# A change to a kernel

A Trainium2 kernel in raw Bass. Each change is traced through the code before it is run; then its result is given, and at the end why.

## The inputs

From the reference program:

~~~python
kernel_name = 'mk_hybrid_d1_jaxref_r8_6d8276'
~~~

The reference program's inputs, by name, type and shape:

~~~text
L0_attn_a_x: float32 [4, 1024, 256]
L0_attn_a_W_rvk: float32 [768, 256]
L0_attn_a_W_out: float32 [256, 256]
L0_attn_a_time_decay: float32 [256]
L0_attn_a_time_first: float32 [256]
L0_attn_b_wq: float32 [256, 256]
L0_attn_b_bq: float32 [256]
L0_attn_b_wk: float32 [256, 256]
L0_attn_b_bk: float32 [256]
L0_attn_b_wv: float32 [256, 256]
L0_attn_b_bv: float32 [256]
L0_attn_b_wg: float32 [256, 256]
L0_attn_b_bg: float32 [256]
L0_attn_b_wo: float32 [256, 256]
L0_attn_b_bo: float32 [256]
L0_attn_b_gn_w: float32 [256]
L0_attn_b_gn_b: float32 [256]
L0_attn_b_gamma: float32 [16]
L0_ffn_router_w: float32 [256, 64]
L0_ffn_router_bias: float32 [64]
L0_ffn_wg: float32 [64, 256, 64]
L0_ffn_wu: float32 [64, 256, 64]
L0_ffn_wd: float32 [64, 64, 256]
L0_ffn_swg: float32 [2, 256, 256]
L0_ffn_swu: float32 [2, 256, 256]
L0_ffn_swd: float32 [2, 256, 256]
~~~

## The kernel

This version passes the check below. Parts that the changes do not touch are left out, as marked.

~~~python
from contextlib import ExitStack
import concourse.bass as bass
from concourse import mybir
P = 128
F32 = mybir.dt.float32
BF16 = mybir.dt.bfloat16
I32 = mybir.dt.int32
U32 = mybir.dt.uint32
ALU = mybir.AluOpType
ACT = mybir.ActivationFunctionType
AX_X = mybir.AxisListType.X
EPS = 1e-5
class Arena:
    def __init__(self, tensor, floats):
        self.tensor, self.floats, self.at = tensor, floats, 0
    def take(self, *shape, at=None):
        n = 1
        for s in shape:
            n *= s
        start = self.at if at is None else at
        assert start + n <= self.floats, (start, n, self.floats)
        if at is None:
            self.at += n
        piece = self.tensor[:, start:start + n]
        if len(shape) == 2:
            piece = piece.rearrange("p (a b) -> p a b", a=shape[0])
        if len(shape) == 3:
            piece = piece.rearrange("p (a b c) -> p a b c", a=shape[0], b=shape[1])
        if len(shape) == 4:
            piece = piece.rearrange("p (a b c d) -> p a b c d", a=shape[0], b=shape[1], c=shape[2])
        return piece
# ... lines 32 to 42 left out
class Chain:
    def __init__(self, engine, sem, per_turn=0, turn=0, before=0):
        self.engine, self.sem, self.n = engine, sem, 0
        self.base = per_turn * turn + before
    def step(self, instruction):
        self.n += 1
        instruction.then_inc(self.sem, 1)
    def settled(self):
        self.engine.wait_ge(self.sem, self.base + self.n)
    def link(self, instruction):
        self.step(instruction)
        self.settled()
def one_tile(ap, t):
    names = " ".join("abc"[:len(ap.shape) - 2])
    return ap[(slice(None), bass.ds(t, 1)) + (slice(None),) * (len(ap.shape) - 2)].rearrange(
        f"p o {names} -> p (o {names.split()[0]}) {' '.join(names.split()[1:])}")
def time_mix(nc, k, x, w_rvk, w_out, time_decay, time_first):
# ... lines 60 to 63 left out
    BLK = N // P
    HALVES = B * T // N
    UNITS = HALVES * CH
    RING = 4
    R_MIN = 36.0
    assert T == 2 * N and CH == 2 and BLK == 4 and 2 * C == N
    arena = k.arena
    arena.at = 0
# ... lines 72 to 75 left out
    first = arena.take(CH)
# ... lines 77 to 104 left out
    with ExitStack() as ctx:
        sem = Sems(nc, ctx, "mix")
# ... lines 107 to 109 left out
        def sums(engine, steps, n):
            b, h, c = place(n)
            i, before = n % RING, slice(h * N, (h + 1) * N)
# ... lines 113 to 131 left out
        def _(act):
# ... lines 133 to 139 left out
            steps = Chain(act, sem("exp_steps"))
# ... lines 141 to 253 left out
        def _(pool):
            k.make_constants(pool)
            pool.wait_ge(k.const_made, k.CONSTS)
            steps = Chain(pool, sem("pool_steps"))
# ... lines 258 to 274 left out
        def _(dve):
# ... lines 276 to 282 left out
            steps = Chain(dve, sem("steps"))
            def leads():
# ... lines 285 to 288 left out
                steps.link(dve.tensor_tensor(lead, first, decay, ALU.subtract))
# ... lines 290 to 313 left out
            def differences(n):
                _, h, c = place(n)
                before, after = slice(h * N, (h + 1) * N), slice(h * N + 1, (h + 1) * N + 1)
                pk = rkv[n % 2][0]
                dve.wait_ge(sem("k_ready"), n + 1)
                steps.link(dve.tensor_tensor_scan(o[:, c, after], fall[:, c:c + 1].to_broadcast([P, N]), pk[:, :],
                                                  o[:, c, h * N:h * N + 1], ALU.add, ALU.max))
                dve.scalar_tensor_tensor(delta[:, n % RING, :], pk[:, :], decay[:, c:c + 1], o[:, c, before],
                                         ALU.add, ALU.subtract).then_inc(sem("k_free"), 1)
            def states(n):
                b, h, c = place(n)
                i, after, start = n % RING, slice(h * N + 1, (h + 1) * N + 1), slice(h * N, h * N + 1)
# ... lines 326 to 330 left out
                dve.wait_ge(sem("steps"), steps.n - 1)
# ... lines 332 to 367 left out
class Slots:
    TAIL = 8
    NOWHERE = 32768
    def __init__(self, nc, tokens, width, experts, choices):
        self.tiles = tokens * choices // P + experts
        self.pairs = tokens * choices
# ... lines 374 to 380 stand in the diff
        self.k, self.sem, self.ring, self.transfers, self.first = k, sem, ring, transfers, first
        self.G, self.K = ring.shape[1], ring.shape[2]
    def free(self, engine, t):
        if t - self.first >= self.G:
            engine.wait_ge(self.sem("added"), 2 * self.K * ((t - self.first - self.G) // 2 + 1))
    def gather(self, pool, t, apart=False):
        self.free(pool, t)
        for i in range(self.K):
            before = self.K * (t - self.first) + i - 2
            if apart and before >= 0:
                turn, place = divmod(before // self.K, self.G)
                pool.wait_ge(self.sem(f"in{(self.first + place) % self.G}_{i % 2}"),
                             16 * (self.K // 2 * turn + before % self.K // 2 + 1))
            pool.indirect_dma_start(out=self.ring[:, t % self.G, i, :], in_=self.k.slots.y, out_offset=None,
                                    in_offset=bass.IndirectOffsetOnAxis(ap=self.k.slot[:, t, i:i + 1], axis=0))\
# ... lines 396 to 402 stand in the diff
            self.add_part(dve, pair, turn, place, i)
    def add_part(self, dve, pair, turn, place, i):
        k = self.k
        for j in range(2):
            if i == 0:
                for parity in range(min(self.transfers, 2)):
# ... lines 409 to 413 left out
            weight = k.gate[:, bass.ds(2 * pair + j, 1), i:i + 1].rearrange("p o i -> p (o i)")
            dve.scalar_tensor_tensor(tile, self.ring[:, place + j, i, :], weight, tile, ALU.mult, ALU.add)\
                .then_inc(self.sem("added"), 1)
    def add_tile(self, dve, t, turn, place):
        k = self.k
        tile = one_tile(k.res, t)
        for i in range(self.K):
# ... lines 421 to 425 left out
            weight = k.gate[:, bass.ds(t, 1), i:i + 1].rearrange("p o i -> p (o i)")
            dve.scalar_tensor_tensor(tile, self.ring[:, place, i, :], weight, tile, ALU.mult, ALU.add)\
                .then_inc(self.sem("added"), 1)
    def settled(self, dve, pairs):
        dve.wait_ge(self.sem("added"), 2 * self.K * (pairs - self.first // 2))
def experts(nc, k, phase, turn, scatters, early, sum_tiles, router_w, router_bias, w_gu, w_d, sw_gu, sw_d, out=None, first=None):
    NT, D = k.res.shape[1], k.res.shape[2]
    E = router_w.shape[1]
    F = w_d.shape[1]
    K = 4
    KH = D // P
    BLK = 4
    N = BLK * P
    NB = NT // BLK
    SH = sw_d.shape[0] // P
    NX = k.slots.tiles
    slots = k.slots
    x_slots = slots.x
    FB = early
    FFN_LATER = range(FB, NB)
    W = x_slots.shape[1]
    arena = k.arena
    arena.at = 0
    TRING, LRING, HRING = 4, 3, SH + 2
    xn = arena.take(NT, W)
# ... lines 451 to 463 left out
    wd = arena.take(E, D, at=0)
    arena.at = E * D
    wgu = arena.take(KH, E, 2 * F)
    slot, gate = k.slot, k.gate
    expert_row = arena.take(NX).bitcast(I32)
# ... lines 469 to 474 left out
    over = arena.take(E).bitcast(I32)
    rows = arena.take(2, E).bitcast(I32)
    fresh = arena.take(E)
    since = arena.take(E)
# ... lines 479 to 483 left out
    within = arena.take(BLK * K).bitcast(I32)
    odd = arena.take(BLK * K).bitcast(I32)
    gate_max = arena.take(NT)
    gate_sum = arena.take(NT)
    tile_no = arena.take(2)
    tile_expert = arena.take(2)
    tile_expert_i = arena.take(2).bitcast(I32)
# ... lines 491 to 501 left out
    rest = arena.take(NT, K).bitcast(I32)
    assert arena.at <= (first.TOP if first else k.ZERO_AT - 8 * k.LEAD)
    arena.at = at_experts
    XRING, XTRING, YRING, RING = (8, 2, 4, 8) if scatters else (5, 3, 4, 8)
    HTRING = 3 if scatters else 4
    xin = arena.take(XRING, 2, W)
    xt = arena.take(XTRING, 2 * KH * P)
    weights = arena.take(3, 2, KH, 2 * F)
    sig = arena.take(2, 2 * P)
    ht = arena.take(HTRING, 2 * P)
# ... lines 512 to 521 stand in the diff
    if sum_tiles:
        arena.at = 0
        chosen_y = arena.take(G, K, D)
        late_sgu = arena.take(KH, 2 * SH * P)
        late_sd = arena.take(SH, D)
        late_xn = arena.take(max(len(FFN_LATER), 1), BLK, D)
        late_xnt = arena.take(2, KH * N).rearrange("p r (h n) -> p r h n", n=N)
# ... lines 529 to 531 left out
        assert arena.at <= E * D + 2 * KH * E * F
    if first:
        ends, count, rows = first.ends, first.count, first.rows
        place_of, rows_of, shift = first.place_of, first.rows_of, first.shift
    SEEN = first.SEEN if first else 0
    DONE = first.ROUTED if first else 0
    SENT = first.SENT if first else 0
    LEAD = 0 if first else k.LEAD
    order = [DONE] + list(range(DONE)) + list(range(DONE + 1, NB))
# ... lines 541 to 544 left out
    assert NB - AHEAD < FB <= NB
    with ExitStack() as ctx:
        sem = Sems(nc, ctx, phase)
# ... lines 548 to 563 left out
        handed = {"slots": sem("slots_handed"), "y": sem("y_handed")}
# ... lines 565 to 569 left out
        def route_sync(sp):
            sp.dma_start(rw, router_w.rearrange("(h p) n -> p h n", p=P)).then_inc(sem("rw"), 16)
            sp.dma_start(bias, router_bias.rearrange("(o e) -> o e", o=1).to_broadcast([P, E])).then_inc(sem("bias"), 16)
# ... lines 573 to 575 left out
            def load_down(first, end):
                sp.dma_start(wd[0:F, first:end], w_d[first:end].rearrange("e f d -> f e d")).then_inc(k.wd_in, 16)
            assert XN_END % D == 0 and SGU_END % D == 0
            for n in range(NB):
                if n == NB - 2:
                    sp.wait_ge(sem("tile_expert"), 1)
                    sp.dma_start(slots.expert.rearrange("(p j) -> p j", j=2), tile_expert_i[0:NX // 2])\
                        .then_inc(sem("expert_out"), 16)
                    sp.wait_ge(sem("expert_out"), 16)
                    sp.dma_start(expert_row[0:1], slots.expert.rearrange("(o n) -> o n", o=1)).then_inc(sem("expert_in"), 16)
                if n == NB - 1:
                    sp.wait_ge(sem("gu_full"), SH * FB)
# ... lines 588 to 590 left out
                if n < NB - 1:
# ... lines 592 to 594 left out
                    load_down(BLK * n * W // D, BLK * (n + 1) * W // D)
            sp.wait_ge(sem("expert_in"), 16)
            sp.wait_ge(sem("wgu"), 16)
            hand_over(sp, "slots")
        def route_tensor(pe):
# ... lines 600 to 680 left out
            for n in range(FB):
# ... lines 682 to 688 left out
                if n + 1 < FB:
# ... lines 690 to 693 left out
                if n + 1 < FB:
# ... lines 695 to 701 left out
            pe.wait_ge(sem("gu_full"), SH * FB)
            pe.wait_ge(sem("down_full"), 2 * FB)
            hand_over(pe, "slots")
        def route_scalar(act):
# ... lines 706 to 714 left out
            def keep_transposes(n, h):
                act.wait_ge(sem("tp_full"), KH * turn_of[n] + h + 1)
                if n >= TRING:
                    if n - TRING < FB:
# ... lines 719 to 760 left out
            for n in range(FB):
# ... lines 762 to 768 left out
                if n + 1 < FB:
# ... lines 770 to 772 left out
                if n + 1 < FB:
# ... lines 774 to 777 left out
            act.wait_ge(sem("gates_shifted"), 1)
            act.activation(gate, gate, ACT.Exp).then_inc(sem("gate_exps"), 1)
# ... lines 780 to 782 left out
            act.wait_ge(sem("sg_ready"), SH * FB)
            act.wait_ge(sem("gate_exps"), 1)
            hand_over(act, "slots")
        def route_gpsimd(pool):
            pool.iota(tile_no[0:NX // 2], [[P, 2]], base=0, channel_multiplier=2 * P,
                      allow_small_or_imprecise_dtypes=True).then_inc(sem("tables"), 1)
            powers = Chain(pool, sem("power_steps"))
            columns = Chain(pool, sem("column_steps"))
            def power(first, end):
                pool.wait_ge(sem("var_ready"), end)
                powers.link(pool.tensor_tensor(rstd[:, first:end], rstd[:, first:end],
                                               k.minus_half[:, 0:BLK * (end - first)].rearrange("p (n j) -> p n j", j=BLK),
                                               ALU.pow))
                pool.tensor_tensor(offset[:, first:end], offset[:, first:end], rstd[:, first:end], ALU.mult)\
                    .then_inc(sem("moments_ready"), end - first)
            if scatters:
                def number_pairs():
                    return pool.iota(xn[:, BLK * DONE:, D + K:D + 2 * K], [[K * P, NT - BLK * DONE], [1, K]],
                                     base=K * P * BLK * DONE - slots.NOWHERE, channel_multiplier=K,
                                     allow_small_or_imprecise_dtypes=True)
            else:
                pool.memset(xn[:, :, D:W], 0.0).then_inc(sem("tables"), 1)
# ... lines 805 to 812 left out
            for n in range(SENT, NB):
                pool.wait_ge(sem("xn_done"), BLK * (n + 1))
                pool.wait_ge(sem("slots_ready"), n + 2 if n else 1)
                for j in range(BLK):
# ... lines 817 to 825 left out
                    for i in range(K):
                        column = slot[:, t, i:i + 1]
                        last_term = (first.rest[:, t - BLK:t - BLK + 1, i] if n < DONE else rest[:, t, i:i + 1])
                        columns.link(pool.tensor_tensor(column, column, last_term, ALU.add))
                        pool.indirect_dma_start(out=x_slots, in_=xn[:, t, :], in_offset=None,
                                                out_offset=bass.IndirectOffsetOnAxis(ap=slot[:, t, i:i + 1], axis=0))\
# ... lines 832 to 837 left out
            hand_over(pool, "slots")
        def route_vector(dve):
            steps = Chain(dve, sem("steps"))
# ... lines 841 to 850 left out
            def choose(n):
# ... lines 852 to 857 left out
                steps.link(dve.tensor_tensor(biased, lg[:, :, :], bias.unsqueeze(1).to_broadcast([P, BLK, E]), ALU.add))
# ... lines 859 to 867 left out
                steps.link(dve.tensor_tensor(by_choice,
                                             k.iota64[:, 0:E].unsqueeze(1).unsqueeze(1).to_broadcast([P, BLK, K, E]),
                                             choice.unsqueeze(3).to_broadcast([P, BLK, K, E]), ALU.is_equal))
# ... lines 871 to 874 left out
            def slots_of(n):
# ... lines 876 to 881 left out
                else:
                    steps.step(dve.tensor_tensor(place, ranks[:, 0:BLK, :], place_of.unsqueeze(1).to_broadcast(over_tiles),
# ... lines 884 to 886 left out
                steps.link(dve.tensor_scalar(over, count[:, now], float(P - 1), None, ALU.add))
                steps.link(dve.tensor_scalar(rows[:, now], over, -P, None, ALU.bitwise_and))
                if n == 0:
                    steps.link(dve.tensor_tensor_scan(ends[:, n], k.ones_f[:, 0:E], rows[:, now], 0.0, ALU.mult, ALU.add))
                    steps.link(dve.tensor_tensor(shift, ends[:, n], rows[:, now], ALU.subtract))
                    steps.link(dve.tensor_tensor(place, place, shift.unsqueeze(1).to_broadcast(over_tiles), ALU.add))
                else:
                    steps.link(dve.tensor_tensor(fresh, rows[:, now], rows[:, old], ALU.subtract))
                    steps.link(dve.tensor_tensor_scan(ends[:, n], k.ones_f[:, 0:E], fresh, ends[:, n - 1, E - 1:E],
                                                      ALU.mult, ALU.add))
                    steps.step(dve.tensor_tensor(newer, place, rows_of.unsqueeze(1).to_broadcast(over_tiles), ALU.is_ge))
                    steps.link(dve.tensor_tensor(since, ends[:, n], rows[:, now], ALU.subtract))
                    steps.link(dve.tensor_tensor(moved, since, shift, ALU.subtract))
                    steps.link(dve.tensor_tensor(newer, newer, moved.unsqueeze(1).to_broadcast(over_tiles), ALU.mult))
                    steps.link(dve.tensor_tensor(place, place, newer, ALU.add))
                by_choice = hot[n % LRING].rearrange("p (t i) e -> p t i e", i=K)
                for tiles in ((slice(0, BLK // 2), slice(BLK // 2, BLK)) if n == 0 else (slice(0, BLK),)):
                    count_of = tiles.stop - tiles.start
                    cells = slice(K * tiles.start, K * tiles.stop)
                    steps.link(dve.tensor_tensor(picked[:, cells].rearrange("p (t i) e -> p t i e", i=K), by_choice[:, tiles],
                                                 place[:, tiles].unsqueeze(2).to_broadcast([P, count_of, K, E]), ALU.mult))
                    steps.link(dve.tensor_reduce(slot_f[:, cells], picked[:, cells], AX_X, ALU.add))
                    here = slice(BLK * n + tiles.start, BLK * n + tiles.stop)
# ... lines 910 to 914 left out
                    steps.link(dve.scalar_tensor_tensor(rest_here, odd[:, cells], float(1 - P), within[:, cells],
# ... lines 916 to 921 left out
                steps.link(dve.tensor_tensor(rows_of, rows[:, now], shift, ALU.add))
            def pick_gates(n):
                by_choice = hot[n % LRING].rearrange("p (t i) e -> p t i e", i=K)
                dve.wait_ge(sem("lg_copied"), n + 1)
                steps.link(dve.tensor_tensor(picked.rearrange("p (t i) e -> p t i e", i=K), by_choice,
                                             logit[n % LRING].unsqueeze(2).to_broadcast([P, BLK, K, E]), ALU.mult))
                steps.link(dve.tensor_reduce(gate[:, BLK * n:BLK * (n + 1), :].rearrange("p t i -> p (t i)"), picked,
                                             AX_X, ALU.add))
# ... lines 930 to 932 left out
                dve.wait_ge(sem("sg_ready"), q + 1)
                if q >= HRING:
                    dve.wait_ge(sem("down_full"), 2 * ((q - HRING) // SH + 1))
                dve.tensor_tensor(sht[:, q % HRING, :], sg[:, q % 2, :], up_ps[q % 2][:, :], ALU.mult)\
                    .then_inc(sem("sht_ready"), 1)
            def add_down(n, half):
# ... lines 939 to 944 stand in the diff
                every_end = ends.rearrange("p n e -> p (n e)")
                dve.wait_ge(sem("tables"), 1)
                for j in range(2):
                    steps.link(dve.tensor_scalar(passed, every_end[0:HALF], tile_no[0:HALF, j:j + 1], None, ALU.is_le))
                    steps.link(dve.tensor_reduce(tile_expert[0:HALF, j:j + 1], passed, AX_X, ALU.add))
                steps.link(dve.tensor_copy(tile_expert_i[0:HALF], tile_expert[0:HALF]))
# ... lines 951 to 986 left out
            for n in range(FB):
                a = n + AHEAD
                if n:
                    add_down(n - 1, 1)
                multiply(n, 2)
                if a <= NB:
                    pick_gates(a - 1)
# ... lines 994 to 999 stand in the diff
                if n + 1 < FB:
                    multiply(n + 1, 1)
                if a < NB:
# ... lines 1003 to 1016 stand in the diff
        def exp_sem(name):
            return sem("exp_" + name)
        xt_ps, h_ps, y_ps = narrow[0:2], narrow[2:4], wide
        x_v = x_slots.rearrange("(s p t) d -> s p t d", p=P, t=2)
        y_v = slots.y.rearrange("(s p t) d -> s p t d", p=P, t=2)
        NP = NX // 2
        HIDDEN, DOWN = 2, 4
        Y_LANDED = 32 if scatters else 16
# ... lines 1025 to 1032 left out
        def copy_weights(engine, expert, n, j):
            return engine.tensor_copy(weights[:, n % 3, j], wgu[:, :, bass.ds(expert, 1), :].rearrange("p h o n -> p h (o n)"))
        def down_of(expert):
            return wd[0:F, bass.ds(expert, 1), :].rearrange("p o n -> p (o n)")
        def experts_sync(sp):
            def load(n):
                if n >= XRING:
                    sp.wait_ge(exp_sem("xt_full"), n - XRING + 1)
                    if scatters:
                        sp.wait_ge(exp_sem("targets"), (n - XRING) // 2 + 1)
                sp.dma_start(xin[:, n % XRING], x_v[n]).then_inc(exp_sem(f"x_in{n % XRING}"), 16)
            def store(n):
# ... lines 1045 to 1059 stand in the diff
            else:
                for s in range(NP + DOWN):
                    if s + XRING < NP:
                        load(s + XRING)
                    if s >= DOWN:
                        store(s - DOWN)
                for at in range(YRING):
                    sp.wait_ge(exp_sem(f"y_out{at}"), Y_LANDED * NP // YRING)
            hand_over(sp, "y")
        def experts_tensor(pe):
            def transposes(n):
                pe.wait_ge(exp_sem(f"x_in{n % XRING}"), 16 * (n // XRING + 1))
                if n >= 2:
                    pe.wait_ge(exp_sem("xt_read"), n - 1)
                for j in range(2):
                    for h in range(KH):
                        last = pe.transpose(xt_ps[n % 2][:, (j * KH + h) * P:(j * KH + h + 1) * P],
                                            xin[:, n % XRING, j, h * P:(h + 1) * P], k.ident[:, :])
# ... lines 1078 to 1089 left out
            def down(n):
# ... lines 1091 to 1095 left out
                for j in range(2):
                    rows = slice(j * F, (j + 1) * F)
                    last = pe.matmul(y_ps[n % 2][:, j, 0:D], ht[rows, n % HTRING, j * P:(j + 1) * P],
                                     wd_pair[rows, n % HTRING, :], start=True, stop=True)
# ... lines 1100 to 1115 left out
        def experts_scalar(act):
# ... lines 1117 to 1124 left out
            def silu(n):
# ... lines 1126 to 1128 left out
                act.activation(sig[F:2 * F, n % 2], h_ps[n % 2][0:F, 0:2 * P], ACT.Silu).then_inc(exp_sem("sig_ready"), 1)
            def stage_down(n):
                if n == 0:
                    act.wait_ge(k.wd_in, 16 * WD_LOADS * turn)
# ... lines 1133 to 1136 left out
                for j in range(0 if scatters else 1, 2):
                    act.activation(wd_pair[j * F:(j + 1) * F, n % HTRING, :], down_of(held[n][j]), ACT.Copy)\
# ... lines 1139 to 1144 left out
                    stage_down(s - HIDDEN)
            act.wait_ge(exp_sem("xt_read"), NP)
            act.wait_ge(exp_sem("sig_ready"), NP)
            act.wait_ge(exp_sem("wd_ready1"), NP)
            if scatters:
                act.wait_ge(exp_sem("wd_ready0"), NP)
# ... lines 1151 to 1167 stand in the diff
            held = {}
            def gate_up(n):
                if n % RING == 0:
                    load_experts(mybir.EngineType.Pool, held, n)
                if n >= 3:
                    pool.wait_ge(exp_sem("h_full"), n - 2)
                for j in range(2):
                    copy_weights(pool, held[n][j], n, j).then_inc(exp_sem("weights_ready"), 1)
            def stage_down(n):
                if n == 0:
                    pool.wait_ge(k.wd_in, 16 * WD_LOADS * turn)
                if n >= HTRING:
                    pool.wait_ge(exp_sem("y_full"), n - HTRING + 1)
                pool.tensor_copy(wd_pair[0:F, n % HTRING, :], down_of(held[n][0])).then_inc(exp_sem("wd_ready0"), 1)
# ... lines 1182 to 1189 left out
        def experts_vector(dve):
            held = {}
            steps = Chain(dve, exp_sem("target_steps"))
# ... lines 1193 to 1197 left out
                for j in range(2):
                    copy_weights(dve, held[n][j], n, j).then_inc(exp_sem("weights_ready"), 1)
            def find_targets(n):
                for i in range(2):
                    dve.wait_ge(exp_sem(f"x_in{(n + i) % XRING}"), 16 * ((n + i) // XRING + 1))
                tails = xin[:, n % XRING:n % XRING + 2, :, D:].rearrange("p s t d -> p (s t) d")
# ... lines 1204 to 1211 stand in the diff
                if n >= HTRING:
                    dve.wait_ge(exp_sem("y_full"), n - HTRING + 1)
                for j in range(2):
                    cols = slice(j * P, (j + 1) * P)
                    product = dve.tensor_tensor(ht[j * F:(j + 1) * F, n % HTRING, cols], sig[F:2 * F, n % 2, cols],
                                                h_ps[n % 2][F:2 * F, cols], ALU.mult)
                product.then_inc(exp_sem("ht_ready"), 1)
            def keep_y(n):
                dve.wait_ge(exp_sem("y_full"), n + 1)
                if n >= YRING:
                    dve.wait_ge(exp_sem(f"y_out{n % YRING}"), Y_LANDED * (n // YRING))
                dve.tensor_copy(ytile[:, n % YRING], y_ps[n % 2][:, :, 0:D]).then_inc(exp_sem("y_kept"), 1)
            if scatters:
                gate_up(0)
                gate_up(1)
                dve.wait_ge(exp_sem("every_expert"), 16)
# ... lines 1228 to 1247 left out
        if not sum_tiles:
            k.late = FB, rstd, offset
# ... lines 1250 to 1253 left out
        def sum_sync(sp):
# ... lines 1255 to 1257 left out
            for at in range(YRING):
                sp.wait_ge(exp_sem(f"y_out{at}"), Y_LANDED * NP // YRING)
            for t in range(sum_tiles):
                choices.load(sp, t)
            view = out.rearrange("b (t p) c -> p (b t) c", p=P)
            for n in range(NB):
                tiles = slice(BLK * n, BLK * (n + 1))
# ... lines 1265 to 1315 left out
        def sum_scalar(act):
            if not LATE:
                return
            def normalise(m):
                n = FB + m
# ... lines 1321 to 1356 left out
        def sum_vector(dve):
# ... lines 1358 to 1363 left out
            def add_choices(pair):
                if pair >= PAIRS * FB:
                    dve.wait_ge(sum_sem("down_read"), pair - PAIRS * FB + 1)
                choices.add_pair(dve, pair, 2 * pair // G, 2 * pair % G)
            def add_down(m, half):
                dve.wait_ge(sum_sem("down_full"), 2 * m + half + 1)
                at = BLK * (FB + m) + 2 * half
                tiles = k.res[:, at:at + 2, :]
                dve.tensor_tensor(tiles, tiles, down_ps[:, :, :], ALU.add).then_inc(sum_sem("down_read"), 1)
            assert LATE == 1 and PAIRS == 2
            for pair in range(SUMMED):
# ... lines 1375 to 1377 left out
                if pair == 6:
                    add_down(0, 0)
                if pair == 8:
                    add_down(0, 1)
# ... lines 1382 to 1410 left out
class FirstBlocks:
    SEEN, ROUTED, SENT = 3, 2, 1
    def __init__(self, k, experts, router_w, router_bias, spare_at):
        arena, self.k, self.sem = k.arena, k, None
        self.router_w, self.router_bias = router_w, router_bias
        self.landed = k.first_landed
        self.D = k.res.shape[2]
        self.BLK, self.K, self.E = 4, k.gate.shape[2], experts
        BLK, K, E, R = self.BLK, self.K, self.E, self.ROUTED
        KH, NB = self.D // P, k.res.shape[1] // BLK
        W = self.D + k.slots.TAIL
        here = arena.at
        arena.at = arena.floats - (NB + 8) * E - 208
# ... lines 1424 to 1426 left out
        self.rows = arena.take(2, E).bitcast(I32)
# ... lines 1428 to 1434 left out
        self.rest = arena.take(BLK, K).bitcast(I32)
        arena.at = 0
        self.xn = arena.take(BLK * R, W)
# ... lines 1438 to 1440 left out
        assert arena.at >= 3 * BLK * W
        self.logit = arena.take(R, BLK, E)
        self.EARLY_END = arena.at
        arena.at = 4 * K * self.D
# ... lines 1445 to 1451 left out
        self.row = arena.take(BLK * K).bitcast(I32)
        self.within = arena.take(BLK * K).bitcast(I32)
        self.odd = arena.take(BLK * K).bitcast(I32)
        self.over = arena.take(E).bitcast(I32)
        self.fresh = arena.take(E)
        self.since = arena.take(E)
        self.moved = arena.take(E)
        arena.at = max(arena.at, 5 * BLK * W)
# ... lines 1460 to 1462 left out
        arena.at = here
    def load(self, sp):
        sp.dma_start(self.rw, self.router_w.rearrange("(h p) n -> p h n", p=P)).then_inc(self.sem("first_w"), 16)
        sp.dma_start(self.bias, self.router_bias.rearrange("(o e) -> o e", o=1).to_broadcast([P, self.E]))\
            .then_inc(self.sem("first_w"), 16)
# ... lines 1468 to 1477 left out
    def power(self, pool, powers, first, end):
        pool.wait_ge(self.sem("first_var"), end)
        here = self.rstd[:, first:end]
        powers.link(pool.tensor_tensor(here, here, self.k.minus_half[:, 0:self.BLK * (end - first)]
                                       .rearrange("p (n j) -> p n j", j=self.BLK), ALU.pow))
        pool.tensor_tensor(self.offset[:, first:end], self.offset[:, first:end], here, ALU.mult)\
            .then_inc(self.sem("first_rstd"), end - first)
# ... lines 1485 to 1503 left out
        at = n * self.BLK * self.E
# ... lines 1505 to 1518 left out
    def choose(self, dve, steps, n):
        BLK, K, E = self.BLK, self.K, self.E
# ... lines 1521 to 1524 left out
        steps.link(dve.tensor_tensor(self.biased, self.logit[:, n], self.bias.unsqueeze(1).to_broadcast([P, BLK, E]),
# ... lines 1526 to 1534 left out
        steps.link(dve.tensor_tensor(by_choice, self.k.iota64[:, 0:E].unsqueeze(1).unsqueeze(1).to_broadcast([P, BLK, K, E]),
                                     choice.unsqueeze(3).to_broadcast([P, BLK, K, E]), ALU.is_equal))
# ... lines 1537 to 1541 left out
        BLK, E = self.BLK, self.E
# ... lines 1543 to 1555 left out
    def pick_gates(self, dve, steps, n):
        BLK, K, E = self.BLK, self.K, self.E
        steps.link(dve.tensor_tensor(self.picked.rearrange("p (t i) e -> p t i e", i=K),
                                     self.hot[n].rearrange("p (t i) e -> p t i e", i=K),
                                     self.logit[:, n].unsqueeze(2).to_broadcast([P, BLK, K, E]), ALU.mult))
        steps.link(dve.tensor_reduce(self.k.gate[:, BLK * n:BLK * (n + 1), :].rearrange("p t i -> p (t i)"), self.picked,
                                     AX_X, ALU.add))
    def places(self, dve, steps, n, bank):
        BLK, K, E = self.BLK, self.K, self.E
# ... lines 1565 to 1567 left out
        place, count, rows, ends, shift = self.place, self.count, self.rows, self.ends, self.shift
# ... lines 1569 to 1572 left out
        else:
            steps.step(dve.tensor_tensor(place, ranks[:, 0:BLK, :], self.place_of.unsqueeze(1).to_broadcast(over_tiles), ALU.add))
            steps.link(dve.tensor_tensor(count[:, now], ranks[:, BLK, :], count[:, old], ALU.add))
        dve.sem_inc(self.sem("first_read"), 1)
        steps.link(dve.tensor_scalar(self.over, count[:, now], float(P - 1), None, ALU.add))
        steps.link(dve.tensor_scalar(rows[:, now], self.over, -P, None, ALU.bitwise_and))
        if n == 0:
            steps.link(dve.tensor_tensor_scan(ends[:, n], self.k.ones_f[:, 0:E], rows[:, now], 0.0, ALU.mult, ALU.add))
            steps.link(dve.tensor_tensor(shift, ends[:, n], rows[:, now], ALU.subtract))
            steps.link(dve.tensor_tensor(place, place, shift.unsqueeze(1).to_broadcast(over_tiles), ALU.add))
        else:
            steps.link(dve.tensor_tensor(self.fresh, rows[:, now], rows[:, old], ALU.subtract))
            steps.link(dve.tensor_tensor_scan(ends[:, n], self.k.ones_f[:, 0:E], self.fresh, ends[:, n - 1, E - 1:E],
                                              ALU.mult, ALU.add))
            steps.step(dve.tensor_tensor(self.newer, place, self.rows_of.unsqueeze(1).to_broadcast(over_tiles), ALU.is_ge))
            steps.link(dve.tensor_tensor(self.since, ends[:, n], rows[:, now], ALU.subtract))
            steps.link(dve.tensor_tensor(self.moved, self.since, shift, ALU.subtract))
            steps.link(dve.tensor_tensor(self.newer, self.newer, self.moved.unsqueeze(1).to_broadcast(over_tiles), ALU.mult))
            steps.link(dve.tensor_tensor(place, place, self.newer, ALU.add))
    def slots_of(self, dve, steps, n):
        BLK, K, E = self.BLK, self.K, self.E
# ... lines 1594 to 1615 left out
    def number_pairs(self, pool):
        K, D = self.K, self.D
        pool.iota(self.xn[:, :, D + K:D + 2 * K], [[K * P, self.BLK * self.ROUTED], [1, K]], base=-self.k.slots.NOWHERE,
                  channel_multiplier=K, allow_small_or_imprecise_dtypes=True).then_inc(self.sem("first_numbers"), 1)
    def scatter(self, pool):
# ... lines 1621 to 1623 left out
        for at in range(self.BLK * self.K):
# ... lines 1625 to 1627 left out
            pool.indirect_dma_start(out=self.k.slots.x, in_=self.xn[:, t, :], in_offset=None,
                                    out_offset=bass.IndirectOffsetOnAxis(ap=self.k.slot[:, t, i:i + 1], axis=0))\
                .then_inc(self.landed[at % 2], 16)
def retention(nc, k, w_qk, w_vg, w_o, b_q, b_k, b_vg, b_o, gn_w, gn_b, gamma, sw_gu, sw_d, router_w, router_bias, batches):
    B = batches
    NT, D = k.res.shape[1], k.res.shape[2]
    TB = NT // B
    HEADS = gamma.shape[0]
    DH = D // HEADS
# ... lines 1637 to 1639 left out
    BLK = 4
# ... lines 1641 to 1645 left out
    arena = k.arena
    arena.at = 0
# ... lines 1648 to 1678 left out
    update = arena.take(CH, P)
# ... lines 1680 to 1685 left out
    W = 3 * P + 1
# ... lines 1687 to 1696 left out
    first = FirstBlocks(k, router_w.shape[1], router_w, router_bias, masked_at + GR * 4 * P)
# ... lines 1698 to 1712 left out
    with ExitStack() as ctx:
        sem = Sems(nc, ctx, "ret")
        first.sem = sem
        choices = Choices(k, sem, chosen_y, k.gate.shape[2])
        def bank(name):
            return ctx.enter_context(nc.psum_tensor(f"ret_{name}", [P, N], F32))
# ... lines 1719 to 1722 left out
        up = pj[1]
# ... lines 1724 to 1746 left out
        def _(sp):
            def rows(dst, src, width, loaded):
                sp.dma_start(dst, src.rearrange("(o n) -> o n", o=1).to_broadcast([P, width])).then_inc(loaded, 16)
            def column(dst, src, loaded):
# ... lines 1751 to 1757 left out
            column(bias_t[:, 0], b_q, sem("w_qk"))
            column(bias_t[:, 1], b_k, sem("w_qk"))
            for h in range(CH):
                sp.dma_start(wvg[:, h], w_vg[h * P:(h + 1) * P]).then_inc(sem("w_vg"), 16)
            column(bias_t[:, 2], b_vg[D:2 * D], sem("w_vg"))
            rows(bias_v, b_vg[0:D], D, sem("w_vg"))
# ... lines 1764 to 1776 left out
            column(gnw, gn_w, sem("w_o"))
            column(gnb, gn_b, sem("w_o"))
            rows(bias_o, b_o, D, sem("w_o"))
# ... lines 1780 to 1782 left out
        def _(pe):
# ... lines 1784 to 1837 left out
            def chunks(b):
# ... lines 1839 to 1860 left out
                for j in range(TB):
# ... lines 1862 to 1867 left out
                    for c in range(CH):
                        for g in range(GR):
                            if c == 0:
                                pe.wait_ge(sem("sc_read"), GR * (TB * b + j) + g + 1)
                            rows = slice(2 * DH * g, 2 * DH * (g + 1))
# ... lines 1873 to 2092 left out
        def _(pool):
            powers_made = Chain(pool, sem("power_steps"))
# ... lines 2095 to 2120 left out
            def constants():
# ... lines 2122 to 2126 left out
                pool.affine_select(out=reverse, in_=reverse, compare_op=ALU.not_equal, fill=1.0, base=1 - P,
                                   pattern=[[1, P]], channel_multiplier=1).then_inc(sem("reverse"), 1)
                pool.wait_ge(sem("blocks"), 1)
                cells = blocks.rearrange("p (a b) -> p a b", b=DH)
                pool.affine_select(out=cells, in_=cells, compare_op=ALU.is_ge, fill=0.0, base=0,
                                   pattern=[[-DH, HC], [0, DH]], channel_multiplier=1).then_inc(sem("blocks"), 1)
                pool.wait_ge(sem("blocks"), 2)
                pool.affine_select(out=cells, in_=cells, compare_op=ALU.is_ge, fill=0.0, base=DH - 1,
                                   pattern=[[DH, HC], [0, DH]], channel_multiplier=-1).then_inc(sem("blocks"), 1)
# ... lines 2136 to 2183 left out
        def _(dve):
# ... lines 2185 to 2188 left out
            def statistics(b, h):
# ... lines 2190 to 2192 left out
                steps = Chain(dve, sem("ln_steps"), (2 * BLK + 2) * H, b, (2 * BLK + 2) * h)
# ... lines 2194 to 2227 left out
            def chunk(b, j):
                steps = Chain(dve, sem("state_steps"), 1 + 2 * (TB - 1), b, 0 if j == 0 else 1 + 2 * j)
# ... lines 2230 to 2240 left out
                if j < TB - 1:
                    dve.wait_ge(sem("up_full"), UP_TURN * b + j + 1)
                    dve.tensor_tensor(update, up[:, 0:2 * P].rearrange("p (c n) -> p c n", c=CH),
                                      blocks.unsqueeze(1).to_broadcast([P, CH, P]), ALU.mult).then_inc(sem("up_read"), 1)
# ... lines 2245 to 2250 left out
            def sum_rows(b):
                dve.wait_ge(sem("ret_kept"), b + 1)
                dve.tensor_reduce(sums[:, 0, :], row_parts, AX_X, ALU.add).then_inc(sem("row_sums"), 1)
# ... lines 2254 to 2264 left out
            def gate(b):
                steps = Chain(dve, sem("gate_steps"), 1 + CH, b)
# ... lines 2267 to 2275 left out
            def gate_last(b):
                steps = Chain(dve, sem("gate_steps"), 1 + CH, b)
# ... lines 2278 to 2295 left out
            c = Chain(dve, sem("setup"))
# ... lines 2297 to 2348 left out
            looking = Chain(dve, sem("first_steps"))
# ... lines 2350 to 2395 left out
class Kept:
    CONSTS = 7
    LEAD = 2
    def __init__(self, nc, ctx):
        def sb(name, shape, dt):
            return ctx.enter_context(nc.sbuf_tensor(name, shape, dt))
        self.nc = nc
        self.ident = sb("ident", [P, P], F32)
        self.gate = sb("gate", [P, 32, 4], F32)[:, :, :]
# ... lines 2405 to 2413 left out
        self.slots = Slots(nc, 32 * P, 256, 64, 4)
        self.ZEROINGS = self.slots.tiles // 4
        self.wd_in = ctx.enter_context(nc.semaphore("wd_in"))
# ... lines 2417 to 2419 left out
        self.arena = Arena(sb("arena", [P, floats], F32), floats)
# ... lines 2421 to 2424 left out
    def zero_slots(self, sp, parts):
        sp.wait_ge(self.const_ready, self.CONSTS)
        x = self.slots.x
        rows = x.rearrange("(n p r) d -> n p (r d)", p=P, r=4)
        for n in parts:
            sp.dma_start(rows[n], self.zero[:, 0:4 * x.shape[1]]).then_inc(self.slots_zeroed, 16)
    def make_constants(self, pool):
# ... lines 2432 to 2438 left out
        pool.iota(self.iota64[:, :], [[1, 64]], base=0, channel_multiplier=0,
                  allow_small_or_imprecise_dtypes=True).then_inc(made, 1)
        pool.wait_ge(made, self.CONSTS)
        pool.affine_select(out=self.ident[:, :], in_=self.ident[:, :], compare_op=ALU.not_equal, fill=1.0, base=0,
                           pattern=[[-1, P]], channel_multiplier=1).then_inc(self.const_ready, 1)
        pool.affine_select(out=self.tri_bf[:, :], in_=self.tri_bf[:, :], compare_op=ALU.is_gt, fill=0.0, base=0,
                           pattern=[[1, P]], channel_multiplier=-1).then_inc(self.const_ready, 1)
# ... lines 2446 to 2453 left out
        first = retention(nc, k, w_qk, w_vg, w_o, b_q, b_k, b_vg, b_o, gn_w, gn_b, gamma, sw_gu, sw_d, router_w, router_bias, x.shape[0])
# ... lines 2455 to 2461 left out
    D = g[a + "x"].shape[-1]
# ... lines 2463 to 2494 left out
~~~

## The check

Each version is built for the chip and then run in the instruction-level simulator with its race detector on. The run must end, and the outputs must be finite and agree with the reference within bounds. A version can fail by a data race, a semaphore race, a deadlock, NaN or inf, wrong values, a read of memory that it has not written, or a refusal by the build. The simulator fills memory that was never written with NaN and refuses most reads of bytes that still belong to an earlier tile. The race detector takes semaphore waits and drains, with what follows from them, as order. Queue order serves between TensorE's matmuls and transposes, except in the row-tile case below; on another engine it does not order a compute instruction's write after an earlier compute instruction's read, whatever the distance. It also counts as data races, when nothing orders them, two engines on one PSUM bank and 32-partition quadrant, reads included; two matmuls from different row tiles of one tiling mode into one bank and quadrant; and two Pool instructions in which different Q7 cores both read or both write the same 16 partitions, the cores being counted from each operand's start partition. A wait on an engine's compute instruction covers its earlier compute instructions. Most reads of SBUF or PSUM bytes last written under another tensor's name are refused, padding included.

## Change 1, to the kernel above

~~~diff
--- before.py
+++ after.py
@@ -374,7 +374,7 @@
         assert self.pairs <= self.NOWHERE
         self.x = nc.dram_tensor("slots_x", (self.tiles * P, width + self.TAIL), F32, kind="Internal").ap()
         self.y = nc.dram_tensor("slots_y", (self.tiles * P, width), F32, kind="Internal").ap()
-        self.y_of = nc.dram_tensor("pairs_y", (self.pairs, width), F32, kind="Internal").ap()
+        self.y_of = nc.dram_tensor("pairs_y", (self.pairs + 8 * P, width), F32, kind="Internal").ap()
         self.expert = nc.dram_tensor("slots_expert", (self.tiles,), I32, kind="Internal").ap()
 class Choices:
     def __init__(self, k, sem, ring, transfers, first=0):
@@ -396,7 +396,7 @@
                 .then_inc(self.sem(f"in{t % self.G}_{i % 2}"), 16)
     def load(self, sp, t):
         self.free(sp, t)
-        rows = self.k.slots.y_of.rearrange("(t p i) d -> t p i d", p=P, i=self.K)
+        rows = self.k.slots.y_of[0:self.k.slots.pairs].rearrange("(t p i) d -> t p i d", p=P, i=self.K)
         sp.dma_start(self.ring[:, t % self.G], rows[t]).then_inc(self.sem(f"in{t % self.G}_0"), 16)
     def add_pair(self, dve, pair, turn, place):
         for i in range(self.K):
@@ -512,10 +512,11 @@
     wd_pair = arena.take(HTRING, D)
     ytile = arena.take(YRING, 2, D)
     if scatters:
-        every_expert = arena.take(NX).bitcast(I32)
+        target_of = arena.take(NX)
+        every_expert = target_of.bitcast(I32)
         hits = arena.take(4, K)
-        target = arena.take(4)
         goes_to = every_expert
+        unused = arena.take(2 * YRING)
     elif out is None:
         assert arena.at <= arena.floats
     G = 8
@@ -939,6 +940,10 @@
                 dve.wait_ge(sem("down_full"), 2 * n + half + 1)
                 tiles = k.res[:, BLK * n + 2 * half:BLK * n + 2 * half + 2, :]
                 dve.tensor_tensor(tiles, tiles, down_ps[:, :, :], ALU.add).then_inc(sem("down_read"), 1)
+            def shift_gates():
+                steps.link(dve.tensor_reduce(gate_max, gate, AX_X, ALU.max))
+                steps.link(dve.tensor_tensor(gate, gate, gate_max.unsqueeze(2).to_broadcast([P, NT, K]), ALU.subtract))
+                dve.sem_inc(sem("gates_shifted"), 1)
             def name_pages():
                 HALF = NX // 2
                 passed = picked.rearrange("p t e -> p (t e)")[0:HALF, 0:NB * E]
@@ -994,6 +999,8 @@
                 multiply(n, 3)
                 if n + 1 < FB:
                     multiply(n + 1, 0)
+                else:
+                    shift_gates()
                 if a < NB:
                     choose(a)
                 add_down(n, 0)
@@ -1003,14 +1010,11 @@
                     slots_of(a)
                 if a == NB - 1:
                     name_pages()
-            add_down(FB - 1, 1)
-            steps.link(dve.tensor_reduce(gate_max, gate, AX_X, ALU.max))
-            steps.link(dve.tensor_tensor(gate, gate, gate_max.unsqueeze(2).to_broadcast([P, NT, K]), ALU.subtract))
-            dve.sem_inc(sem("gates_shifted"), 1)
             dve.wait_ge(sem("gate_exps"), 1)
             steps.link(dve.tensor_reduce(gate_sum, gate, AX_X, ALU.add))
             steps.link(dve.reciprocal(gate_sum, gate_sum))
             steps.link(dve.tensor_tensor(gate, gate, gate_sum.unsqueeze(2).to_broadcast([P, NT, K]), ALU.mult))
+            add_down(FB - 1, 1)
             dve.wait_ge(sem("sht_ready"), SH * FB)
             dve.wait_ge(sem("down_read"), 2 * FB)
             hand_over(dve, "slots")
@@ -1045,15 +1049,15 @@
                 sp.wait_ge(exp_sem("y_kept"), n + 1)
                 sp.dma_start(y_v[n], ytile[:, n % YRING]).then_inc(exp_sem(f"y_out{n % YRING}"), 16)
             sp.wait_ge(sem(f"landed{NB - 1}"), LANDED)
-            load(0)
-            load(1)
+            for n in range(3):
+                load(n)
+            first, end = BLK * (NB - 1) * W // D, BLK * NB * W // D
+            sp.dma_start(wd[0:F, first:end], w_d[first:end].rearrange("e f d -> f e d")).then_inc(k.wd_in, 16)
             if scatters:
                 sp.dma_start(every_expert, slots.expert.rearrange("(o n) -> o n", o=1).to_broadcast([P, NX]))\
                     .then_inc(exp_sem("every_expert"), 16)
-            for n in range(2, XRING):
+            for n in range(3, XRING):
                 load(n)
-            first, end = BLK * (NB - 1) * W // D, BLK * NB * W // D
-            sp.dma_start(wd[0:F, first:end], w_d[first:end].rearrange("e f d -> f e d")).then_inc(k.wd_in, 16)
             if scatters:
                 for n in range(XRING, NP):
                     load(n)
@@ -1151,17 +1155,21 @@
             hand_over(act, "y")
         def experts_gpsimd(pool):
             if scatters:
+                columns = Chain(pool, exp_sem("column_steps"))
+                columns.link(pool.iota(unused, [[P, 2 * YRING]], base=slots.pairs, channel_multiplier=1,
+                                       allow_small_or_imprecise_dtypes=True))
                 for n in range(NP):
                     if n % 2 == 0:
                         pool.wait_ge(exp_sem("targets"), n // 2 + 1)
                     pool.wait_ge(exp_sem("y_kept"), n + 1)
-                    if n >= 2:
-                        pool.wait_ge(exp_sem(f"y_out{(n - 2) % YRING}"), Y_LANDED * ((n - 2) // YRING + 1))
                     for j in range(2):
+                        column = slice(2 * n + j, 2 * n + j + 1)
+                        at = (2 * n + j) % (2 * YRING)
+                        columns.link(pool.tensor_scalar(goes_to[:, column], target_of[:, column], float(slots.NOWHERE),
+                                                        unused[:, at:at + 1], ALU.add, ALU.min))
                         pool.indirect_dma_start(
-                            out=slots.y_of, in_=ytile[:, n % YRING, j, :], in_offset=None, bounds_check=slots.pairs - 1,
-                            oob_is_err=False, out_offset=bass.IndirectOffsetOnAxis(
-                                ap=goes_to[:, 2 * n + j:2 * n + j + 1], axis=0))\
+                            out=slots.y_of, in_=ytile[:, n % YRING, j, :], in_offset=None,
+                            out_offset=bass.IndirectOffsetOnAxis(ap=goes_to[:, column], axis=0))\
                             .then_inc(exp_sem(f"y_out{n % YRING}"), 16)
                 hand_over(pool, "y")
                 return
@@ -1204,8 +1212,7 @@
                 here = every_expert[:, 2 * n:2 * n + 4].unsqueeze(2).to_broadcast([P, 4, K])
                 steps.link(dve.tensor_tensor(hits, tails[:, :, 0:K], here, ALU.is_equal))
                 steps.link(dve.tensor_tensor(hits, hits, tails[:, :, K:2 * K], ALU.mult))
-                steps.link(dve.tensor_reduce(target, hits, AX_X, ALU.add))
-                steps.link(dve.tensor_scalar(goes_to[:, 2 * n:2 * n + 4], target, float(slots.NOWHERE), None, ALU.add))
+                steps.link(dve.tensor_reduce(target_of[:, 2 * n:2 * n + 4], hits, AX_X, ALU.add))
                 dve.sem_inc(exp_sem("targets"), 1)
             def multiply(n):
                 dve.wait_ge(exp_sem("sig_ready"), n + 1)
~~~

### Trace

1. Hunks in order.
- `y_of` grows from `self.pairs` to `self.pairs + 8 * P` rows.
- `Choices.load` slices `y_of[0:pairs]` before its rearrange.
- Arena: `target_of` (NX floats) becomes the base name and `every_expert` its I32 view; `target` (4) goes and `unused` (2*YRING) comes.
- `shift_gates` is defined, touching gate, gate_max and `gates_shifted`.
- `shift_gates` is called in the last trip of the FB loop.
- `add_down(FB - 1, 1)` moves behind the gate normalisation.
- experts_sync: three loads, then the last `wd` load, then `every_expert`, then loads 3 and up.
- experts_gpsimd: an iota, one tensor_scalar per column, no bounds check, and the `y_out` wait for n-2 is gone. `column_steps` is a new semaphore.
- find_targets reduces straight into `target_of`; the DVE add of NOWHERE is gone.

2. Sizes. `Slots(nc, 32 * P, 256, 64, 4)` gives pairs = 16384, tiles NX = 128 + 64 = 192, NP = 96. `y_of` has 16384 + 1024 = 17408 rows. The slice `[0:16384]` splits as t=32, p=128, i=4, which is exactly 16384. Without the slice t would be 34; with it `rows[t]` names the same rows as before.

3. Are all new indices in range with no bounds check? The iota writes `unused[p, c] = 16384 + 128c + p`, c in 0..7, so 16384..17407. A filled slot has hit value pair - 32768. Adding 32768 gives pair, at most 16383, and min with `unused` leaves it. An empty slot sums to 0, gives 32768, and min gives `unused`, at most 17407. The last row of the tensor is 17407. All values are below 2^24, so fp32 holds them exactly and the I32 output is exact. In range.

4. Can an index repeat inside one DMA? The Trainium skill's DMA page says duplicates within one scatter must be avoided. The `+ p` term makes the 128 spare rows distinct, and real pairs are distinct. No repeat.

5. Can two scatters in flight write one spare row? Column `at = (2n + j) % 8`: n=0 uses 0,1; n=1 uses 2,3; n=3 uses 6,7; n=4 uses 0,1 again. Before scatter 4, Pool waits `y_kept >= 5`. keep_y(4) on DVE first waits `y_out0 >= 32 * 1`, meaning both scatters of n=0 have landed. For n=50: at = 4,5, shared with n=46; keep_y(50) waits `y_out2 >= 32*12 = 384`, which covers n = 2, 6, ..., 46, twelve tiles. For n=95: `y_out3 >= 32*23 = 736` covers 3..91, which is 23 tiles. The removed n-2 wait is replaced by this four-tile distance, and the spare rows have exactly that period.

6. Did the removed wait protect anything else? The ytile slot n % 4 is protected by the same keep_y wait. The increment on `y_out{n%4}` for tile n is issued only after the wait for all earlier increments of that semaphore, so no early completion can meet a wait: the total 32*(n//4) is the full sum of issued increments. Up to four tiles, eight DMAs of 128 rows, can be in flight. The Trainium skill names a 16 KiB per partition carveout, with tx and rx rings on 16 partitions each; about 1024 pairs at 16 B stay well inside it.

7. In-place conversion. DVE's find_targets(n), n even, reads `every_expert[:, 2n:2n+4]` in `hits`, links, multiplies, links, then reduces into `target_of[:, 2n:2n+4]`. Does this destroy experts still to be read? find_targets(n+2) reads 2n+4 onward, so no. Both names are the same arena tensor, so no foreign-name read arises. The increment of `targets` follows a settled link.

8. Pool: at n=0 it waits `targets >= 1`, covering columns 0..3, used by n=0 and n=1; n=2 waits 2; n=94 waits 48, with columns 188..191. It reads float `target_of[:, column]` and writes the same four bytes as int. The link waits on `column_steps` before the indirect DMA reads the column. The first link also settled the iota before `unused` is read. The operands are SBUF, [P,1], fp32 with one immediate and one pointer scalar; no PSUM operand reaches Pool. Legal by what the Trainium skill states.

9. Does the early iota land on bytes still in use? `unused` lies behind `at_experts`, beyond wd (16384 floats) and wgu. Pool's outstanding route scatters read `xn`, floats 0..8447, and `slot`. Other engines' route scratch in that area is guarded by `hand_over(pool, "slots")`, whose body is left out. DVE's `gate_up(0)` likewise writes `weights` in that area directly after the handover, which suits a blocking one. The body itself is not printed.

10. Space: the scatter layout was NX + 16 + 4 and is NX + 16 + 8, growth of 4 floats, 16 bytes. `floats` and `at_experts` are left out, so the total cannot be formed.

11. `wd` load order: first = 4*7*264//256 = 28, end = 33, floats 7168..8447, the tail of xn. Its reader, the block NB-1 scatter, is covered by `landed{NB-1}`, waited above it. Loads 0..2 need no ring wait, since XRING is 8 or 5; range(3, XRING) completes it without a gap or repeat. `every_expert` is still waited with 16 by DVE. The `wd_in` total is unchanged.

12. `shift_gates` at n = FB-1: are all gates picked? pick_gates(a-1) runs for a = n + AHEAD <= NB; its last call is at n = NB - AHEAD. The assert `NB - AHEAD < FB` puts that at or before FB-1, and within the trip it precedes `multiply(n, 3)`. After it, `choose(a)` needs a < NB, but a = FB-1+AHEAD >= NB, so nothing picks again. pick_gates links its reduce. gate_max is taken separately from the printed scratch; lines 491 to 501 are left out.

13. Could waiting for `gate_exps` before `add_down(FB-1, 1)` make a cycle? The Exp on ScalarE needs `gates_shifted` and its own FB loop. That loop needs matmuls and products; DVE has issued every multiply by then. The final down half on TensorE can need at most the read of the previous half, `add_down(FB-1, 0)`, which stays in the loop. The increment numbered 2*FB of `down_read` is waited by DVE after issuing it. TensorE's handover needs `down_full`, not `down_read`. Among the printed lines no cycle forms.

14. Does the moved residual write race? `add_down` still waits `down_full >= 2*FB`, and DVE waits `down_read >= 2 * FB` before handing over. The gate chain touches other memory. In order.

15. Spare rows are never read: load stops at row 16383. For real rows the final sync waits `y_out{at} >= 32*96//4 = 768`, all 24 tiles of each slot with two scatters each, before load reads `y_of`.

16. Weighing: the riskiest new access is the repeated write of spare rows without the n-2 wait; it closes at keep_y's wait on `y_out{n % YRING}`. Remaining doubt is the unseen arena total and the handover body. The forecast is a pass.

Verdict before the run: it passes the check (chance of passing: 88 in 100).

### Result

The version passed the check. It also gave the right result on a Trainium2 chip.

## Why change 1 passed

A near version failed with a data race:

~~~text
RaceCondition: Single-core race (core 0)
WRITE(pairs_y) without proper synchronization with prior op WRITE(pairs_y) that updates moe2_exp_y_out2 to 32, but this WRITE only waited on moe2_exp_y_out2 >= 0 since its last clear or decrement (91 increments before that are not counted). Both are SDMA packets (numbered per (queue, engine) ring, over the whole run, in the order their producers registered them): prior is packet #389 on SWDGE queue 0 (qPoolDynamic) engine 14; current is packet #392 on SWDGE queue 0 (qPoolDynamic) engine 14: same ring (engine 14), but no packet from #389 up to (not including) #392 carries DMB or WB, and a bit o [cut]
[cut]
~~~

From that version to this one:

~~~diff
--- before.py
+++ after.py
@@ -375,5 +375,5 @@
         self.x = nc.dram_tensor("slots_x", (self.tiles * P, width + self.TAIL), F32, kind="Internal").ap()
         self.y = nc.dram_tensor("slots_y", (self.tiles * P, width), F32, kind="Internal").ap()
-        self.y_of = nc.dram_tensor("pairs_y", (self.pairs + P, width), F32, kind="Internal").ap()
+        self.y_of = nc.dram_tensor("pairs_y", (self.pairs + 8 * P, width), F32, kind="Internal").ap()
         self.expert = nc.dram_tensor("slots_expert", (self.tiles,), I32, kind="Internal").ap()
 class Choices:
@@ -517,5 +517,5 @@
         hits = arena.take(4, K)
         goes_to = every_expert
-        unused = arena.take(1)
+        unused = arena.take(2 * YRING)
     elif out is None:
         assert arena.at <= arena.floats
@@ -1157,5 +1157,5 @@
             if scatters:
                 columns = Chain(pool, exp_sem("column_steps"))
-                columns.link(pool.iota(unused, [[0, 1]], base=slots.pairs, channel_multiplier=1,
+                columns.link(pool.iota(unused, [[P, 2 * YRING]], base=slots.pairs, channel_multiplier=1,
                                        allow_small_or_imprecise_dtypes=True))
                 for n in range(NP):
@@ -1165,6 +1165,7 @@
                     for j in range(2):
                         column = slice(2 * n + j, 2 * n + j + 1)
+                        at = (2 * n + j) % (2 * YRING)
                         columns.link(pool.tensor_scalar(goes_to[:, column], target_of[:, column], float(slots.NOWHERE),
-                                                        unused, ALU.add, ALU.min))
+                                                        unused[:, at:at + 1], ALU.add, ALU.min))
                         pool.indirect_dma_start(
                             out=slots.y_of, in_=ytile[:, n % YRING, j, :], in_offset=None,
~~~

The weakest place is the spare rows that empty slots are sent to. With an index of 32768 they used to be dropped by `bounds_check=slots.pairs - 1`; now `ALU.min` with `unused` turns them into real writes past row 16383, and the wait on the scatters of tile n - 2 is gone.

The near version had `self.pairs + P` rows and `unused = arena.take(1)`, so every empty slot on partition p wrote row 16384 + p. Its message names two writes of `pairs_y`, the prior one taking `moe2_exp_y_out2` to 32 while the current one had waited only for 0. The prior is likely a scatter of tile 2 and the current one a scatter before tile 6; the message does not name the instructions. It adds that sharing a ring does not order them, which agrees with the Trainium skill's DMA page: completion semaphores order dependent DMAs, a shared queue does not.

Here `at = (2 * n + j) % (2 * YRING)` picks one of eight disjoint sets of 128 rows. A set returns only at tile n + 4. There Pool's `y_kept` wait follows `keep_y`, which waited for `Y_LANDED * (n // YRING)` on the same `y_out` semaphore: at n = 6, `y_out2` >= 32. Real pair rows are distinct, so no other rows meet.

The trace in hindsight. The forecast was right. Step 5 decided it: a period of eight columns is four tiles, exactly the distance that `keep_y` waits for; n = 50 needs 32*12 = 384 and n = 95 needs 32*23 = 736, both of which recount correctly. Step 3's last row, 17407, also holds. Step 11 is incomplete: xn tile 27 occupies floats 7128..7391, so the last `wd` load, from float 7168 on, also overwrites part of a tile that the scatter of block NB-2 reads, not only tiles of block NB-1. The wait for that earlier block is not among the printed lines. Steps 9, 10 and 12 rested partly on left-out lines: the body of `hand_over`, `at_experts` and `floats`, and the arena between the printed takes. Step 13 saw only part of the other engines' loops. The pass settles for this build that the arena fits, that the moved gate chain does not deadlock, and that the checker finds no race over the handover.

To carry over. When a scatter's out-of-range indices become real writes to spare rows and a completion wait is removed, check that the spare rows repeat no sooner than the remaining completion wait covers. A shared SWDGE ring does not supply that order.
